# A change to a kernel

A Trainium2 kernel in raw Bass. Each change is traced through the code before it is run; then its result is given, and at the end why.

## The inputs

The reference program's inputs, by name, type and shape:

~~~text
L0_attn_hidden_states: float32 [8, 512, 128]
L0_attn_norm_w: float32 [128]
L0_attn_in_proj_w: float32 [128, 5152]
L0_attn_conv_w: float32 [3072, 4]
L0_attn_conv_b: float32 [3072]
L0_attn_dt_bias: float32 [32]
L0_attn_A_log: float32 [32]
L0_attn_D: float32 [32]
L0_attn_gate_norm_w: float32 [2048]
L0_attn_out_proj_w: float32 [2048, 128]
L0_ffn_ln1_g: float32 [128]
L0_ffn_ln1_b: float32 [128]
L0_ffn_w1: float32 [512, 128]
L0_ffn_b1: float32 [512]
L0_ffn_ln2_g: float32 [512]
L0_ffn_ln2_b: float32 [512]
L0_ffn_w2: float32 [128, 512]
L0_ffn_b2: float32 [128]
~~~

## The kernel

This version passes the check below. Parts that the changes do not touch are left out, as marked.

~~~python
from contextlib import ExitStack
import concourse.bass as bass
from concourse import mybir
F32 = mybir.dt.float32
F32R = mybir.dt.float32r
BF16 = mybir.dt.bfloat16
ALU = mybir.AluOpType
ACT = mybir.ActivationFunctionType
AX_X = mybir.AxisListType.X
P = 128
NB, S, DM = 8, 512, 128
H, HP, G, NS, KW = 32, 64, 8, 64, 4
DI = H * HP
CH = S // P
NCH = NB * CH
UNITS, R = G // 2, 4
SLOTS = UNITS * R
TILES = 10
CONVS = 6
HID = 512
HT = HID // P
EPS = 1e-5
Z0, X0, B0, C0, DT0 = 0, DI, 2 * DI, 2 * DI + G * NS, 2 * DI + 2 * G * NS
DPROJ = DT0 + H
PLAN = [[0, 1], [2, 3], [4], [5]]
CONV_ORDER = [(q, t) for q in range(UNITS) for r in range(R) for t in PLAN[r]]
NCONV = len(CONV_ORDER)
def tap_numbers():
    found, n = {}, 0
    for q in range(UNITS):
        for r in range(R):
            for shift in range(1, KW):
                for t in PLAN[r]:
                    found[q, t, shift] = n
                    n += 1
    return found
TAP = tap_numbers()
NTAP = len(TAP)
LAG_SSD, LAG_STATE, LAG_Y = 4, 5, 6
XN_SLOT = 8
def back(b, n, lag):
    m = n - lag
    while m < 0:
        b, m = b - 1, m + SLOTS
    if isinstance(b, int) and not 0 <= b < NB:
        return None
    return b, m
def following(b):
    return None if isinstance(b, int) and b + 1 >= NB else b + 1
def misc_plan():
    plan = []
    for q in range(UNITS):
        for r in range(R):
            n = 4 * q + r
            if r == 0:
                plan += [(n, "cb", LAG_SSD, 0), (n, "cb", LAG_SSD, 1), (n, "bt", LAG_SSD, 0)]
            plan.append((n, "s", LAG_STATE, 0))
            plan.append((n, "xt", LAG_SSD, 0))
            if r == 2:
                plan.append((n, "var", 10, 0))
            if r == 3:
                plan.append((n, "rbc", 11, 0))
            if (q, r) == (3, 0):
                plan.append((n, "xo", 16, 0))
            if n == XN_SLOT:
                plan.append((n, "xn", 0, 0))
    return plan
MISC = misc_plan()
PROJ = [(4 * q + r, t) for q in range(UNITS) for r in range(R) for t in PLAN[r] + ["z"]]
assert len(PROJ) % 2 == 0
def proj_position(n, t):
    return PROJ.index((n, t))
assert len(MISC) % 2 == 0
def build(nc, hid_in, norm_w, in_w, conv_w, conv_b, dt_bias, a_log, d_skip, gnorm_w, out_w,
          ln1_g, ln1_b, w1, b1, ln2_g, ln2_b, w2, b2, out):
    ctx = ExitStack()
    with ctx:
        def sb(name, shape, dt=F32):
            return ctx.enter_context(nc.sbuf_tensor(name, shape, dt))
        def pb(name, shape, dt=F32):
            return ctx.enter_context(nc.psum_tensor(name, shape, dt))
        def sem(name):
            return ctx.enter_context(nc.semaphore(name))
        ident4 = sb("ident4", [P, S])
        ident = ident4[:, 0:P]
        ident_b = sb("ident_b", [P, P], BF16)
        sel = sb("sel", [96, SLOTS, 2 * P], BF16)
        blockones = sb("blockones", [P, 2])
        neghalf = sb("neghalf", [P, 8])
        inv_dm = sb("inv_dm", [P, 8])
        eps_c = sb("eps_c", [P, 8])
# ... lines 92 to 98 left out
        cw = sb("cw", [P, UNITS, CONVS, KW])
        cb_bias = sb("cb_bias", [P, UNITS, CONVS])
        dskip = sb("dskip", [P, SLOTS])
# ... lines 102 to 112 left out
        xn_dram = nc.dram_tensor("xn_scratch", (P, NCH, DM), F32, kind="Internal").ap()
        res_dram = nc.dram_tensor("residual_scratch", (P, NCH, DM), F32, kind="Internal").ap()
        x1_dram = nc.dram_tensor("x1_scratch", (P, NCH, DM), F32, kind="Internal").ap()
# ... lines 116 to 119 left out
        conv = sb("conv", [P, 4, S])
        bt = sb("bt", [P, CH, P])
        chan = sb("chan", [P, 2 * CONVS - 1, S])
        gate = sb("gate", [P, R, S])
# ... lines 124 to 126 left out
        cdec = sb("cdec", [P, 4, S])
        pend = sb("pend", [P, 4, CH])
        xw = sb("xw", [P, 2, CH - 1, P])
        hpk = sb("hpk", [P, 2, CH - 1, NS])
        hbd = sb("hbd", [P, 2, CH - 1, P])
        gated = sb("gated", [P, 2, R, S])
        sq = sb("sq", [P, S])
        ssum = sb("ssum", [P, S])
        vtok = sb("vtok", [P, 2 * CH])
        rtok = sb("rtok", [P, 2 * CH])
        rexp = sb("rexp", [P, CH, 2, HP])
        rbs = sb("rbs", [P, S])
        ocm = rexp[:, :, :, :].rearrange("p c a d -> p (c a d)")
        def xn_of(ring, b):
            return ring[:, bass.ds(b % 2, 1), :].rearrange("p a s -> p (a s)")
        def chan_of(q, t):
            return 0 if t == 0 else 1 + (CONVS - 1) * (q % 2) + t - 1
        bank = [pb(f"bank{i}", [P, S]) for i in range(8)]
        proj_bank, bc_bank, misc_bank, y_bank, out_bank = bank[0:2], bank[2:4], bank[4:6], bank[6], bank[7]
# ... lines 146 to 190 left out
        proj_ready = sem("proj_ready")
        z_ready = sem("z_ready")
# ... lines 193 to 201 left out
        acc_init = sem("acc_init")
        tap = sem("tap")
        silu_done = sem("silu_done")
        gate_done = sem("gate_done")
        cb_ready = sem("cb_ready")
        cb_copied = sem("cb_copied")
        bt_ready = sem("bt_ready")
        bt_copied = sem("bt_copied")
        xt_ready = sem("xt_ready")
        xdt_done = sem("xdt_done")
        xw_done = sem("xw_done")
        bc_ready = sem("bc_ready")
        scanned = sem("scanned")
        cdec_done = sem("cdec_done")
        pend_done = sem("pend_done")
        m_done = sem("m_done")
        s_ready = sem("s_ready")
        hstep = sem("hstep")
        hbd_done = sem("hbd_done")
        y_ready = sem("y_ready")
        skipped = sem("skipped")
        gated_done = sem("gated_done")
        sq_done = sem("sq_done")
        ssum_step = sem("ssum_step")
        var_ready = sem("var_ready")
        var_copied = sem("var_copied")
        rstd_step = sem("rstd_step")
        rexp_done = sem("rexp_done")
        rbc_ready = sem("rbc_ready")
        rbc_copied = sem("rbc_copied")
        normed = sem("normed")
        out_copied = sem("out_copied")
        xo_ready = sem("xo_ready")
# ... lines 235 to 237 left out
        out_step = sem("out_step")
# ... lines 239 to 266 left out
        def after(eng, s, per, b, i):
            if isinstance(b, int) and b * per + i + 1 <= 0:
                return
            eng.wait_ge(s, b * per + (i + 1))
        def raw_t(i):
            return work[:, 1024 * i:1024 * i + 1024].rearrange("p (c d) -> p c d", d=DM)
# ... lines 273 to 292 left out
        def tile_sources(q):
            found = []
            bsrc = raw_w2[:, P * q:P * q + P]
            csrc = raw_w2[:, G * NS + P * q:G * NS + P * q + P]
            found.append((0, (bsrc, lambda w: w[:, q, 0, :])))
            found.append((1, (csrc, lambda w: w[:, q, 1, :])))
            for t0, at in ((2, X0), (CONVS, Z0)):
                src = raw_w[:, at + 512 * q:at + 512 * q + 512].rearrange("p (a r d) -> p r a d", a=2, r=R)
                found.append((t0, (src, lambda w, t0=t0: w[:, q, t0:t0 + R, :].rearrange("p r (a d) -> p r a d", a=2))))
            return found
        NSMALL = 3 + 2 * UNITS * 4 + 4 + 4
        def misc_position(kind, n, k=0):
            return [j for j, x in enumerate(MISC) if x[0] == n and x[1] == kind][k]
        def misc_of(kind, n, k=0):
            return misc_bank[misc_position(kind, n, k) % 2][:, :]
# ... lines 308 to 348 left out
            def batch(b):
                if following(b) is not None:
                    sp.wait_ge(xnt_ready, b + 1)
                    sp.dma_start(xn_stage[:, :, :], xn_dram[:, bass.ds((b + 1) * CH, CH), :]).then_inc(staged, 16)
                if not (isinstance(b, int) and b == 0):
                    sp.wait_ge(x1_done, b)
                    sp.dma_start(x1_dram[:, bass.ds((b - 1) * CH, CH), :], r_stage[:, :, :]).then_inc(x1_stored, 16)
                    sp.wait_ge(x1_stored, b * 16)
                if not (isinstance(b, int) and b == NB):
                    sp.dma_start(r_stage[:, :, :], res_dram[:, bass.ds(b * CH, CH), :]).then_inc(res_loaded, 16)
# ... lines 359 to 430 left out
            def slot(b, n):
                q, r = divmod(n, R)
                ssd = back(b, n, LAG_SSD)
                if ssd is not None:
                    bb, m = ssd
                    mq, mr = divmod(m, R)
                    after(gp, xdt_done, SLOTS, bb, m)
                    after(gp, scanned, 2 * SLOTS, bb, 2 * m + 1)
                    after(gp, s_ready, SLOTS, bb, m - 2)
                    for a in range(2):
                        ldec = (lm[:, mr, a, :].rearrange("p (c i) -> p c i", c=CH)[:, 0:CH - 1, P - 1:P]
                                .broadcast_to([P, CH - 1, HP]))
                        gp.tensor_tensor(xw[:, mr % 2, :, HP * a:HP * a + HP],
                                         xdt[:, mr, :].rearrange("p (c d) -> p c d", c=CH)[:, 0:CH - 1, HP * a:HP * a + HP],
                                         ldec, ALU.mult).then_inc(xw_done, 1)
                    after(gp, cb_copied, 2 * UNITS, bb, 2 * mq + 1)
                    after(gp, xw_done, 2 * SLOTS, bb, 2 * m + 1)
                    gp.tensor_tensor(lm[:, mr, :, :], lm[:, mr, :, :], cbs[:, :, :], ALU.mult).then_inc(m_done, 1)
                yy = back(b, n, LAG_Y)
                if yy is not None and yy[1] % R > 0:
                    bb, m = yy
                    after(gp, sq_done, SLOTS, bb, m)
                    after(gp, ssum_step, 3 * UNITS, bb, 3 * (m // R) + m % R - 2)
                    gp.tensor_tensor(ssum[:, :], ssum[:, :], sq[:, :], ALU.add).then_inc(ssum_step, 1)
                if r == 2 and back(b, n, 10) is not None:
                    bb, m = back(b, n, 10)
                    v = m // R
                    after(gp, var_copied, UNITS, bb, v)
                    gp.tensor_tensor(rtok[:, :], vtok[:, :], neghalf[:, 0:2 * CH], ALU.pow).then_inc(rstd_step, 1)
                    after(gp, rstd_step, UNITS, bb, v)
                    after(gp, rbc_ready, UNITS, bb, v - 1)
                    if q == 3:
                        after(gp, xo_ready, 1, b, -1)
                    gp.tensor_tensor(rexp[:, :, :, :].rearrange("p c a d -> p (c a) d"),
                                     rtok[:, :].unsqueeze(2).broadcast_to([P, 2 * CH, HP]),
                                     one_c[:, :].unsqueeze(2).broadcast_to([P, 2 * CH, HP]), ALU.mult).then_inc(rexp_done, 1)
                if r == 3 and back(b, n, 11) is not None:
                    bb, m = back(b, n, 11)
                    v = m // R
                    after(gp, rbc_copied, UNITS, bb, v)
                    after(gp, sq_done, SLOTS, bb, 4 * v + 3)
                    for k in range(R):
                        gp.tensor_tensor(gated[:, v % 2, k, :], gated[:, v % 2, k, :], rbs[:, :], ALU.mult).then_inc(normed, 1)
# ... lines 474 to 487 left out
        def _(act):
# ... lines 489 to 491 left out
            act.wait_ge(w_norm, 1)
            act.activation(wdt_hi[:, :], raw_w2[:, DT0 - 4096:DT0 - 4096 + H], ACT.Copy).then_inc(w_split_dt, 1)
            act.wait_ge(w_norm, 2)
            for q in range(UNITS):
                for t0, src in tile_sources(q):
                    act.activation(src[1](w_hi), src[0], ACT.Copy).then_inc(whi, 1)
            for b in range(NB):
                act.wait_ge(xn_t, b + 1)
                if b >= 2:
                    act.wait_ge(dt_mm, b - 1)
                act.activation(xn_hi[:, b % 2, :], bank[b % 2][:, :], ACT.Copy).then_inc(xnhi, 1)
            act.wait_ge(dtstep_v, 2)
            act.activation(aexp[:, :, :], aexp[:, :, :], ACT.Exp).then_inc(dtstep_a, 1)
            act.wait_ge(dtstep_v, 4)
            act.activation(wk[1], wk[1], ACT.Exp, scale=-1.0).then_inc(dtstep_a, 1)
            act.wait_ge(dtstep_v, 20)
            act.activation(wk[4], wk[4], ACT.Exp, scale=-1.0).then_inc(dtstep_a, 1)
            for i in range(NB):
                act.wait_ge(da_t, i + 1)
                act.activation(da_parts[:, S * i:S * i + S], bank[i % 2][0:96, 0:S // 2].bitcast(BF16), ACT.Copy).then_inc(da_copied, 1)
            act.wait_ge(wo_loaded, 16 * 2 * UNITS)
            act.wait_ge(small_loaded, NSMALL * 16)
            for k in range(SLOTS):
                act.activation(w_out[:, k, :], w_out[:, k, :], ACT.Copy, scale=gnw[:, k:k + 1]).then_inc(wo_scaled, 1)
            act.wait_ge(pr_split, 5)
            act.wait_ge(res_stored, 64)
            act.wait_ge(xnt_ready, 1)
            act.activation(xn_hi[:, 0, :], bank[6][:, :], ACT.Copy).then_inc(hi_done, 1)
            def slot(b, n):
                q, r = divmod(n, R)
                real = not (isinstance(b, int) and b == NB)
                prev = back(b, n, 1)
                if prev is not None:
                    bb, m = prev
                    pq, prr = divmod(m, R)
                    for t in PLAN[prr]:
# ... lines 528 to 534 left out
                        else:
                            after(act, skipped, SLOTS, bb, 4 * (pq - 2) + t - 2)
                        act.activation(chan[:, chan_of(pq, t), :], conv[:, i % 4, :], ACT.Silu).then_inc(silu_done, 1)
                if real:
                    for t in PLAN[r]:
                        ci = CONV_ORDER.index((q, t))
                        after(act, proj_ready, NCONV, b, ci)
                        act.activation(conv[:, ci % 4, :], proj_bank[proj_position(n, t) % 2][:, :], ACT.Identity,
                                       scale=cw[:, q, t, KW - 1:KW], bias=cb_bias[:, q, t:t + 1]).then_inc(acc_init, 1)
                ssd = back(b, n, LAG_SSD)
                if ssd is not None and r == 0:
                    bb, m = ssd
                    v = m // R
                    for a in range(2):
                        after(act, cb_ready, 2 * UNITS, bb, 2 * v + a)
                        after(act, m_done, SLOTS, bb, m - 1)
                        act.activation(cbs[:, a, :], misc_of("cb", n, a), ACT.Copy).then_inc(cb_copied, 1)
                    after(act, bt_ready, UNITS, bb, v)
                    after(act, s_ready, SLOTS, bb, m - 1)
                    act.activation(bt[:, :, :], misc_of("bt", n).rearrange("p (c d) -> p c d", c=CH), ACT.Copy).then_inc(bt_copied, 1)
                if n == XN_SLOT and following(b) is not None:
                    after(act, xnt_ready, 1, b, 1)
                    act.activation(xn_of(xn_hi, following(b)), misc_of("xn", n), ACT.Copy).then_inc(hi_done, 1)
                st = back(b, n, LAG_STATE)
                if st is not None:
                    bb, m = st
                    after(act, hstep, 3 * SLOTS, bb, 3 * m + 2)
                    after(act, y_ready, SLOTS, bb, m - 2)
                    for a in range(2):
                        half = slice(HP * a, HP * a + HP)
                        act.activation(hbd[half, m % 2, :, half], hpk[half, m % 2, :, :], ACT.Copy).then_inc(hbd_done, 1)
                yy = back(b, n, LAG_Y)
                if yy is not None:
                    bb, m = yy
# ... lines 569 to 574 left out
                    else:
                        after(act, ssum_step, 3 * UNITS, bb, 3 * v + m % R - 2)
                        dst = sq[:, :]
                    act.activation(dst, gated[:, v % 2, m % R, :], ACT.Square).then_inc(sq_done, 1)
                if ssd is not None:
                    bb, m = ssd
                    after(act, z_ready, SLOTS, bb, m)
                    after(act, gated_done, SLOTS, bb, m - 4)
                    act.activation(gate[:, m % R, :], proj_bank[proj_position(n, "z") % 2][:, :], ACT.Silu).then_inc(gate_done, 1)
                if r == 3 and back(b, n, 11) is not None:
                    bb, m = back(b, n, 11)
                    v = m // R
                    after(act, rbc_ready, UNITS, bb, v)
                    after(act, normed, SLOTS, bb, 4 * v - 1)
                    act.activation(rbs[:, :], misc_of("rbc", n), ACT.Copy).then_inc(rbc_copied, 1)
                if (q, r) == (2, 3) and back(b, n, 16) is not None:
                    bb, _ = back(b, n, 16)
                    after(act, out_step, SLOTS, bb, SLOTS - 1)
                    after(act, xo_ready, 1, bb, -1)
                    act.activation(ocm[:, :], out_bank[:, :], ACT.Copy).then_inc(out_copied, 1)
            for n in range(SLOTS):
                slot(0, n)
            with act.Fori(1, NB - 1) as b:
# ... lines 598 to 606 left out
            for k in range(2):
                act.wait_ge(q_t, k + 1)
                act.activation((w1t, w2t)[k], bank[1 + k][:, :], ACT.Copy).then_inc(q_copied, 1)
            with act.Fori(0, NB) as b:
                act.wait_ge(f_cent, b + 1)
                act.activation(fsq, fd, ACT.Square).then_inc(f_sq, 1)
                act.wait_ge(f_t, b + 1)
                act.activation(fxt, bank[0][:, :], ACT.Identity, scale=fg1[:, :], bias=fb1[:, :]).then_inc(f_tcopy, 1)
                for c in range(CH):
                    act.wait_ge(f_h, b * CH + (c + 1))
                    act.activation(fge[:, c, :], fh[:, c, :], ACT.Gelu).then_inc(f_gelu, 1)
                for t in range(HT):
                    act.wait_ge(f_nt, b * HT + (t + 1))
                    act.activation(fnt[:, t, :], bank[3 + t % 2][:, :], ACT.Identity, scale=fg2[:, t:t + 1],
                                   bias=fb2[:, t:t + 1]).then_inc(f_ntcopy, 1)
        @block.vector
        def _(dve):
            V = nc.vector
            dve.wait_ge(x_loaded, 64)
            for i in range(4):
                V.tensor_reduce(stat[:, 8 * i:8 * i + 8], xg[i], AX_X, ALU.add).then_inc(mean_sum, 1)
            dve.wait_ge(mean_sum, 4)
            V.tensor_scalar(stat[:, 32:64], stat[:, 0:32], 1.0 / DM, None, ALU.mult).then_inc(mean_sum, 1)
# ... lines 630 to 634 left out
            for i in range(4):
                dve.wait_ge(sqd, i + 1)
                V.tensor_reduce(stat[:, 64 + 8 * i:72 + 8 * i], raw_t(i), AX_X, ALU.add).then_inc(sq_sum, 1)
            dve.wait_ge(w_loaded, 32)
            dve.wait_ge(small_loaded, NSMALL * 16)
# ... lines 640 to 663 left out
            def chain(ins):
                nonlocal step
                step += 1
                ins.then_inc(dtstep_v, 1)
                dve.wait_ge(dtstep_v, step)
# ... lines 669 to 711 left out
            for i in range(NB):
                dve.wait_ge(pr_t, i + 1)
                for c in range(CH):
                    at = S * i + P * c
                    V.tensor_tensor_scan(prod[:, at:at + P], bank[2 + i % 2][0:H, P * c:P * c + P], zeros[:, :], 1.0,
                                         ALU.mult, ALU.add).then_inc(pr_scan, 1)
            dve.wait_ge(pr_scan, NCH)
            res = work[0:H, 0:4096]
# ... lines 720 to 732 left out
            def slot(b, n):
# ... lines 734 to 736 left out
                if ssd is not None:
# ... lines 738 to 740 left out
                    for a in range(2):
                        after(dve, bc_ready, 3 * SLOTS, bb, 3 * m + a)
                        V.tensor_tensor_scan(lm[:, mr, a, :], bc_bank[(3 * m + a) % 2][:, :], ident4[:, :], 0.0,
                                             ALU.mult, ALU.add).then_inc(scanned, 1)
                if real:
                    for shift in range(1, KW):
                        for t in PLAN[r]:
# ... lines 748 to 752 left out
                            V.scalar_tensor_tensor(out=conv[:, ci % 4, shift:S], in0=proj_bank[i % 2][:, 0:S - shift],
                                                   scalar=cw[:, q, t, KW - 1 - shift:KW - shift],
                                                   in1=conv[:, ci % 4, shift:S], op0=ALU.mult, op1=ALU.add).then_inc(tap, 1)
                if ssd is not None:
                    bb, m = ssd
                    mr = m % R
                    after(dve, bc_ready, 3 * SLOTS, bb, 3 * m + 2)
                    pbank = bc_bank[(3 * m + 2) % 2]
                    V.tensor_copy(pend[:, mr, :].unsqueeze(2),
                                  pbank[:, :].rearrange("p (c i) -> p c i", c=CH)[:, :, P - 1:P]).then_inc(pend_done, 1)
                    V.tensor_tensor(cdec[:, mr, :], pbank[:, :], chan[:, chan_of(mq, 1), :], ALU.mult).then_inc(cdec_done, 1)
                yy = back(b, n, LAG_Y)
                if yy is not None:
                    bb, m = yy
                    v, mr = divmod(m, R)
                    after(dve, y_ready, SLOTS, bb, m)
                    after(dve, out_step, SLOTS, bb, m - 8)
                    V.scalar_tensor_tensor(out=gated[:, v % 2, mr, :], in0=chan[:, chan_of(v, 2 + mr), :],
                                           scalar=dskip[:, m:m + 1], in1=y_bank[:, :],
                                           op0=ALU.mult, op1=ALU.add).then_inc(skipped, 1)
                    after(dve, gate_done, SLOTS, bb, m)
                    after(dve, skipped, SLOTS, bb, m)
                    V.tensor_tensor(gated[:, v % 2, mr, :], gated[:, v % 2, mr, :], gate[:, mr, :],
                                    ALU.mult).then_inc(gated_done, 1)
                if ssd is not None:
                    bb, m = ssd
                    mr = m % R
                    after(dve, xt_ready, SLOTS, bb, m)
                    dt_b = (dt_all[:, bass.ds(bb * CH, CH), 8 * mq + mr:8 * mq + mr + 5:4]
                            .unsqueeze(3).broadcast_to([P, CH, 2, HP]))
# ... lines 783 to 786 left out
                if st is not None:
# ... lines 788 to 790 left out
                    sbank = misc_of("s", n)
                    V.tensor_copy(hpk[:, m % 2, 0, :], sbank[:, 0:NS]).then_inc(hstep, 1)
                    after(dve, pend_done, SLOTS, bb, m)
                    for c in range(1, CH - 1):
                        after(dve, hstep, 3 * SLOTS, bb, 3 * m + c - 1)
                        V.scalar_tensor_tensor(out=hpk[:, m % 2, c, :], in0=hpk[:, m % 2, c - 1, :],
                                               scalar=pend[:, m % R, c:c + 1], in1=sbank[:, NS * c:NS * c + NS],
                                               op0=ALU.mult, op1=ALU.add).then_inc(hstep, 1)
                if r == 2 and back(b, n, 10) is not None:
                    bb, m = back(b, n, 10)
                    v = m // R
                    after(dve, var_ready, UNITS, bb, v)
                    after(dve, rstd_step, UNITS, bb, v - 1)
                    V.tensor_scalar(vtok[:, :], misc_of("var", n)[:, 0:2 * CH], 1.0 / (DI // G), EPS, ALU.mult, ALU.add).then_inc(var_copied, 1)
                if n == XN_SLOT and following(b) is not None:
                    after(dve, hi_done, 1, b, 1)
                    V.tensor_tensor(xn_of(xn_lo, following(b)), misc_of("xn", n), xn_of(xn_hi, following(b)).bitcast(F32),
                                    ALU.subtract).then_inc(lo_done, 1)
                if (q, r) == (3, 0) and back(b, n, 16) is not None:
# ... lines 810 to 812 left out
                    xs = r_stage[:, :, :]
                    V.tensor_tensor(xs, misc_of("xo", n).rearrange("p (c d) -> p c d", d=DM), xs, ALU.add).then_inc(x1_done, 1)
            for n in range(SLOTS):
                slot(0, n)
# ... lines 817 to 824 left out
            def qchain(ins):
                nonlocal qn
                qn += 1
                ins.then_inc(q_step, 1)
                dve.wait_ge(q_step, qn)
# ... lines 830 to 835 left out
            MAGIC = 1.5 * 2.0 ** 23
# ... lines 837 to 844 left out
            with dve.Fori(0, NB) as b:
                xs = x1_all[:, bass.ds(b * CH, CH), :]
                V.tensor_reduce(fst[:, 0:4], xs, AX_X, ALU.add).then_inc(f_msum, 1)
                dve.wait_ge(f_msum, 2 * b + 1)
                V.tensor_scalar(fst[:, 24:28], fst[:, 0:4], 1.0 / DM, None, ALU.mult).then_inc(f_msum, 1)
# ... lines 850 to 880 left out
        def _(pe):
            MM, TR = nc.tensor.matmul, nc.tensor.transpose
            pe.wait_ge(consts, 26)
            pe.wait_ge(w_split_dt, 2)
            def dt_products(b):
                pe.wait_ge(xnlo, b + 1)
                for c in range(CH):
                    dst = bank[2 + b // 4][:, H * (CH * (b % 4) + c):H * (CH * (b % 4) + c + 1)]
                    tok = slice(P * c, P * c + P)
                    MM(dst, xn_hi[:, b % 2, tok], wdt_hi[:, :], start=True, stop=False)
                    MM(dst, xn_lo[:, b % 2, tok], wdt_hi[:, :], start=False, stop=False)
                    last = MM(dst, xn_hi[:, b % 2, tok], wdt_lo[:, :], start=False, stop=True)
                last.then_inc(dt_mm, 1)
# ... lines 894 to 924 left out
            def misc_free(b, n, kind, k=0):
                at = misc_position(kind, n, k)
                bb = b
                while True:
                    at -= 2
                    if at < 0:
                        at, bb = at + len(MISC), bb - 1
                        if isinstance(bb, int) and bb < 0:
                            return
                    pn, pkind, lag, pk = MISC[at]
                    who = back(bb, pn, lag) if pkind != "xn" else following(bb)
                    if who is not None:
                        break
                if pkind == "xn":
                    after(pe, lo_done, 1, who, 0)
                    return
                wb, wm = who
                if pkind == "cb":
                    after(pe, cb_copied, 2 * UNITS, wb, 2 * (wm // R) + pk)
                elif pkind == "bt":
                    after(pe, bt_copied, UNITS, wb, wm // R)
                elif pkind == "xt":
                    after(pe, xdt_done, SLOTS, wb, wm)
                elif pkind == "s":
                    after(pe, hstep, 3 * SLOTS, wb, 3 * wm + 2)
                elif pkind == "var":
                    after(pe, var_copied, UNITS, wb, wm // R)
                elif pkind == "rbc":
                    after(pe, rbc_copied, UNITS, wb, wm // R)
                elif pkind == "xo":
                    after(pe, x1_done, 1, wb, 0)
# ... lines 956 to 971 left out
            def transpose_xn(src, dst):
                for c in range(CH):
                    last = TR(dst[:, P * c:P * c + P], src[:, c, :], ident)
                last.then_inc(xnt_ready, 1)
            transpose_xn(xc[0], bank[6])
            def project(b, n, t, who):
                q = n // R
                i = proj_position(n, t)
                proj_free(b, i)
                bb, m = who
                out_b = proj_bank[i % 2][:, :]
                tile = (m // R, CONVS + m % R) if t == "z" else (q, t)
                wh, wl = w_hi[:, tile[0], tile[1], :], w_lo[:, tile[0], tile[1], :]
                if t == 0 and q == 0:
                    after(pe, lo_done, 1, b, 0)
                hi, lo = xn_of(xn_hi, bb), xn_of(xn_lo, bb)
                MM(out_b, wh, hi, start=True, stop=False)
                MM(out_b, wh, lo, start=False, stop=False)
                MM(out_b, wl, hi, start=False, stop=True).then_inc(z_ready if t == "z" else proj_ready, 1)
            def spread(bb, m, k):
                i = 3 * m + k
                pm, pk = divmod(i - 2, 3)
                if pk < 2:
                    after(pe, scanned, 2 * SLOTS, bb, 2 * pm + pk)
                else:
                    after(pe, cdec_done, SLOTS, bb, pm)
                first = (0, P, HP)[k]
                MM(bc_bank[i % 2][:, :], sel[:, m, first:first + P], (pr_parts if k == 2 else da_parts)[:, bass.ds(bb * S, S)],
                   start=True, stop=True).then_inc(bc_ready, 1)
            def slot(b, n):
                q, r = divmod(n, R)
                real = not (isinstance(b, int) and b == NB)
                ssd = back(b, n, LAG_SSD)
                if real:
                    for t in PLAN[r]:
                        project(b, n, t, (b, n))
                if ssd is not None:
                    spread(*ssd, 2)
                yy = back(b, n, LAG_Y)
                if yy is not None:
# ... lines 1012 to 1017 left out
                    for c in range(CH):
# ... lines 1019 to 1021 left out
                        for a in range(2):
                            half = slice(HP * a, HP * a + HP)
                            last = MM(y_bank[half, tok], xdt[:, mr, P * c + HP * a:P * c + HP * a + HP], lm[:, mr, a, tok],
                                      start=(c == 0), stop=True)
                    last.then_inc(y_ready, 1)
                if ssd is not None and r == 0:
                    bb, m = ssd
                    v = m // R
                    after(pe, silu_done, NCONV, bb, CONV_ORDER.index((v, 1)))
                    for a in range(2):
                        half = slice(HP * a, HP * a + HP)
                        misc_free(b, n, "cb", a)
                        for c in range(CH):
                            tok = slice(P * c, P * c + P)
                            last = MM(misc_of("cb", n, a)[:, tok], chan[half, 0, tok], chan[half, chan_of(v, 1), tok],
                                      start=True, stop=True)
                        last.then_inc(cb_ready, 1)
                    misc_free(b, n, "bt")
                    for c in range(CH):
                        last = TR(misc_of("bt", n)[:, P * c:P * c + P], chan[:, 0, P * c:P * c + P], ident)
                    last.then_inc(bt_ready, 1)
                st = back(b, n, LAG_STATE)
                if st is not None:
                    bb, m = st
                    after(pe, xw_done, 2 * SLOTS, bb, 2 * m + 1)
                    after(pe, bt_copied, UNITS, bb, m // R)
                    misc_free(b, n, "s")
                    for a in range(2):
                        half = slice(HP * a, HP * a + HP)
                        for c in range(CH - 1):
                            last = MM(misc_of("s", n)[half, NS * c:NS * c + NS], bt[:, c, half], xw[:, m % 2, c, half],
                                      start=True, stop=True)
                    last.then_inc(s_ready, 1)
                if ssd is not None:
                    bb, m = ssd
                    mq, mr = divmod(m, R)
                    after(pe, silu_done, NCONV, bb, CONV_ORDER.index((mq, 2 + mr)))
                    misc_free(b, n, "xt")
                    for c in range(CH):
                        last = TR(misc_of("xt", n)[:, P * c:P * c + P], chan[:, chan_of(mq, 2 + mr), P * c:P * c + P], ident)
                    last.then_inc(xt_ready, 1)
                if r == 2 and back(b, n, 10) is not None:
                    bb, m = back(b, n, 10)
                    v = m // R
                    after(pe, ssum_step, 3 * UNITS, bb, 3 * v + 2)
                    misc_free(b, n, "var")
                    for c in range(CH):
                        last = MM(misc_of("var", n)[:, 2 * c:2 * c + 2], ssum[:, P * c:P * c + P], blockones[:, :], start=True, stop=True)
                    last.then_inc(var_ready, 1)
                if r == 3 and back(b, n, 11) is not None:
                    bb, m = back(b, n, 11)
                    v = m // R
                    after(pe, rexp_done, UNITS, bb, v)
                    misc_free(b, n, "rbc")
                    for c in range(CH):
                        last = TR(misc_of("rbc", n)[:, P * c:P * c + P], rexp[:, c, :, :].rearrange("p a d -> p (a d)"), ident)
                    last.then_inc(rbc_ready, 1)
                if ssd is not None:
                    project(b, n, "z", ssd)
                if back(b, n, 12) is not None:
# ... lines 1082 to 1085 left out
                    last = MM(out_bank[:, :], w_out[:, m, :], gated[:, (m // R) % 2, m % R, :], start=(m == 0), stop=(m == SLOTS - 1))
                    last.then_inc(out_step, 1)
                if n == XN_SLOT and following(b) is not None:
                    pe.wait_ge(staged, b * 16 + 16)
                    misc_free(b, n, "xn")
                    transpose_xn(xn_stage, misc_of("xn", n))
                if (q, r) == (3, 0) and back(b, n, 16) is not None:
# ... lines 1093 to 1095 left out
                    for c in range(CH):
                        last = TR(misc_of("xo", n)[:, P * c:P * c + P], ocm[:, P * c:P * c + P], ident)
                    last.then_inc(xo_ready, 1)
                if back(b, n + 1, LAG_SSD) is not None:
                    for k in range(2):
# ... lines 1101 to 1110 left out
            pe.wait_ge(q_ones, 1)
            MM(bank[0][:, 0:2], ones, qs[:, 0:2], start=True, stop=True).then_inc(q_tot, 1)
            for k in range(2):
                pe.wait_ge(q_step, 9 + 6 * k)
# ... lines 1115 to 1141 left out
_INS = ["L0_attn_hidden_states", "L0_attn_norm_w", "L0_attn_in_proj_w", "L0_attn_conv_w", "L0_attn_conv_b",
# ... lines 1143 to 1145 left out
def kernel(**inputs):
# ... lines 1147 to 1151 left out
    for name in _INS:
        a = _np.ascontiguousarray(inputs[name])
        arrays[f"in_{name}"] = a
        args.append(nc.dram_tensor(f"in_{name}", a.shape, mybir.dt.from_np(a.dtype), kind="ExternalInput").ap())
    out = nc.dram_tensor("out_tokens", (NB, S, DM), F32, kind="ExternalOutput").ap()
# ... lines 1157 to 1160 left out
~~~

## The check

Each version is built for the chip and then run in the instruction-level simulator with its race detector on. The run must end, and the outputs must be finite and agree with the reference within bounds. A version can fail by a data race, a semaphore race, a deadlock, NaN or inf, wrong values, a read of memory that it has not written, or a refusal by the build. The simulator fills memory that was never written with NaN and refuses most reads of bytes that still belong to an earlier tile.

## Change 1, to the kernel above

~~~diff
--- before.py
+++ after.py
@@ -52,14 +52,14 @@
     for q in range(UNITS):
         for r in range(R):
             n = 4 * q + r
-            if r == 0:
-                plan += [(n, "cb", LAG_SSD, 0), (n, "cb", LAG_SSD, 1), (n, "bt", LAG_SSD, 0)]
-            plan.append((n, "s", LAG_STATE, 0))
-            plan.append((n, "xt", LAG_SSD, 0))
             if r == 2:
                 plan.append((n, "var", 10, 0))
             if r == 3:
                 plan.append((n, "rbc", 11, 0))
+            if r == 0:
+                plan += [(n, "cb", LAG_SSD, 0), (n, "cb", LAG_SSD, 1), (n, "bt", LAG_SSD, 0)]
+            plan.append((n, "xt", LAG_SSD, 0))
+            plan.append((n, "s", LAG_STATE, 0))
             if (q, r) == (3, 0):
                 plan.append((n, "xo", 16, 0))
             if n == XN_SLOT:
@@ -520,6 +520,13 @@
             def slot(b, n):
                 q, r = divmod(n, R)
                 real = not (isinstance(b, int) and b == NB)
+                if real:
+                    for t in PLAN[r]:
+                        ci = CONV_ORDER.index((q, t))
+                        after(act, proj_ready, NCONV, b, ci)
+                        after(act, silu_done, NCONV, b, ci - 4)
+                        act.activation(conv[:, ci % 4, :], proj_bank[proj_position(n, t) % 2][:, :], ACT.Identity,
+                                       scale=cw[:, q, t, KW - 1:KW], bias=cb_bias[:, q, t:t + 1]).then_inc(acc_init, 1)
                 prev = back(b, n, 1)
                 if prev is not None:
                     bb, m = prev
@@ -535,12 +542,14 @@
                         else:
                             after(act, skipped, SLOTS, bb, 4 * (pq - 2) + t - 2)
                         act.activation(chan[:, chan_of(pq, t), :], conv[:, i % 4, :], ACT.Silu).then_inc(silu_done, 1)
-                if real:
-                    for t in PLAN[r]:
-                        ci = CONV_ORDER.index((q, t))
-                        after(act, proj_ready, NCONV, b, ci)
-                        act.activation(conv[:, ci % 4, :], proj_bank[proj_position(n, t) % 2][:, :], ACT.Identity,
-                                       scale=cw[:, q, t, KW - 1:KW], bias=cb_bias[:, q, t:t + 1]).then_inc(acc_init, 1)
+                st = back(b, n, LAG_STATE + 1)
+                if st is not None:
+                    bb, m = st
+                    after(act, hstep, 3 * SLOTS, bb, 3 * m + 2)
+                    after(act, y_ready, SLOTS, bb, m - 2)
+                    for a in range(2):
+                        half = slice(HP * a, HP * a + HP)
+                        act.activation(hbd[half, m % 2, :, half], hpk[half, m % 2, :, :], ACT.Copy).then_inc(hbd_done, 1)
                 ssd = back(b, n, LAG_SSD)
                 if ssd is not None and r == 0:
                     bb, m = ssd
@@ -552,17 +561,32 @@
                     after(act, bt_ready, UNITS, bb, v)
                     after(act, s_ready, SLOTS, bb, m - 1)
                     act.activation(bt[:, :, :], misc_of("bt", n).rearrange("p (c d) -> p c d", c=CH), ACT.Copy).then_inc(bt_copied, 1)
+                if r == 2 and back(b, n, 10) is not None:
+                    bb, m = back(b, n, 10)
+                    v = m // R
+                    after(act, var_ready, UNITS, bb, v)
+                    after(act, rstd_step, UNITS, bb, v - 1)
+                    act.activation(vtok[:, :], misc_of("var", n)[:, 0:2 * CH], ACT.Identity, scale=1.0 / (DI // G),
+                                   bias=eps_c[:, 0:1]).then_inc(var_copied, 1)
+                if r == 3 and back(b, n, 11) is not None:
+                    bb, m = back(b, n, 11)
+                    v = m // R
+                    after(act, rbc_ready, UNITS, bb, v)
+                    after(act, normed, SLOTS, bb, 4 * v - 1)
+                    act.activation(rbs[:, :], misc_of("rbc", n), ACT.Copy).then_inc(rbc_copied, 1)
                 if n == XN_SLOT and following(b) is not None:
                     after(act, xnt_ready, 1, b, 1)
                     act.activation(xn_of(xn_hi, following(b)), misc_of("xn", n), ACT.Copy).then_inc(hi_done, 1)
-                st = back(b, n, LAG_STATE)
-                if st is not None:
-                    bb, m = st
-                    after(act, hstep, 3 * SLOTS, bb, 3 * m + 2)
-                    after(act, y_ready, SLOTS, bb, m - 2)
-                    for a in range(2):
-                        half = slice(HP * a, HP * a + HP)
-                        act.activation(hbd[half, m % 2, :, half], hpk[half, m % 2, :, :], ACT.Copy).then_inc(hbd_done, 1)
+                if (q, r) == (2, 3) and back(b, n, 16) is not None:
+                    bb, _ = back(b, n, 16)
+                    after(act, out_step, SLOTS, bb, SLOTS - 1)
+                    after(act, xo_ready, 1, bb, -1)
+                    act.activation(ocm[:, :], out_bank[:, :], ACT.Copy).then_inc(out_copied, 1)
+                if ssd is not None:
+                    bb, m = ssd
+                    after(act, z_ready, SLOTS, bb, m)
+                    after(act, gated_done, SLOTS, bb, m - 4)
+                    act.activation(gate[:, m % R, :], proj_bank[proj_position(n, "z") % 2][:, :], ACT.Silu).then_inc(gate_done, 1)
                 yy = back(b, n, LAG_Y)
                 if yy is not None:
                     bb, m = yy
@@ -576,22 +600,6 @@
                         after(act, ssum_step, 3 * UNITS, bb, 3 * v + m % R - 2)
                         dst = sq[:, :]
                     act.activation(dst, gated[:, v % 2, m % R, :], ACT.Square).then_inc(sq_done, 1)
-                if ssd is not None:
-                    bb, m = ssd
-                    after(act, z_ready, SLOTS, bb, m)
-                    after(act, gated_done, SLOTS, bb, m - 4)
-                    act.activation(gate[:, m % R, :], proj_bank[proj_position(n, "z") % 2][:, :], ACT.Silu).then_inc(gate_done, 1)
-                if r == 3 and back(b, n, 11) is not None:
-                    bb, m = back(b, n, 11)
-                    v = m // R
-                    after(act, rbc_ready, UNITS, bb, v)
-                    after(act, normed, SLOTS, bb, 4 * v - 1)
-                    act.activation(rbs[:, :], misc_of("rbc", n), ACT.Copy).then_inc(rbc_copied, 1)
-                if (q, r) == (2, 3) and back(b, n, 16) is not None:
-                    bb, _ = back(b, n, 16)
-                    after(act, out_step, SLOTS, bb, SLOTS - 1)
-                    after(act, xo_ready, 1, bb, -1)
-                    act.activation(ocm[:, :], out_bank[:, :], ACT.Copy).then_inc(out_copied, 1)
             for n in range(SLOTS):
                 slot(0, n)
             with act.Fori(1, NB - 1) as b:
@@ -756,27 +764,6 @@
                 if ssd is not None:
                     bb, m = ssd
                     mr = m % R
-                    after(dve, bc_ready, 3 * SLOTS, bb, 3 * m + 2)
-                    pbank = bc_bank[(3 * m + 2) % 2]
-                    V.tensor_copy(pend[:, mr, :].unsqueeze(2),
-                                  pbank[:, :].rearrange("p (c i) -> p c i", c=CH)[:, :, P - 1:P]).then_inc(pend_done, 1)
-                    V.tensor_tensor(cdec[:, mr, :], pbank[:, :], chan[:, chan_of(mq, 1), :], ALU.mult).then_inc(cdec_done, 1)
-                yy = back(b, n, LAG_Y)
-                if yy is not None:
-                    bb, m = yy
-                    v, mr = divmod(m, R)
-                    after(dve, y_ready, SLOTS, bb, m)
-                    after(dve, out_step, SLOTS, bb, m - 8)
-                    V.scalar_tensor_tensor(out=gated[:, v % 2, mr, :], in0=chan[:, chan_of(v, 2 + mr), :],
-                                           scalar=dskip[:, m:m + 1], in1=y_bank[:, :],
-                                           op0=ALU.mult, op1=ALU.add).then_inc(skipped, 1)
-                    after(dve, gate_done, SLOTS, bb, m)
-                    after(dve, skipped, SLOTS, bb, m)
-                    V.tensor_tensor(gated[:, v % 2, mr, :], gated[:, v % 2, mr, :], gate[:, mr, :],
-                                    ALU.mult).then_inc(gated_done, 1)
-                if ssd is not None:
-                    bb, m = ssd
-                    mr = m % R
                     after(dve, xt_ready, SLOTS, bb, m)
                     dt_b = (dt_all[:, bass.ds(bb * CH, CH), 8 * mq + mr:8 * mq + mr + 5:4]
                             .unsqueeze(3).broadcast_to([P, CH, 2, HP]))
@@ -796,12 +783,27 @@
                         V.scalar_tensor_tensor(out=hpk[:, m % 2, c, :], in0=hpk[:, m % 2, c - 1, :],
                                                scalar=pend[:, m % R, c:c + 1], in1=sbank[:, NS * c:NS * c + NS],
                                                op0=ALU.mult, op1=ALU.add).then_inc(hstep, 1)
-                if r == 2 and back(b, n, 10) is not None:
-                    bb, m = back(b, n, 10)
-                    v = m // R
-                    after(dve, var_ready, UNITS, bb, v)
-                    after(dve, rstd_step, UNITS, bb, v - 1)
-                    V.tensor_scalar(vtok[:, :], misc_of("var", n)[:, 0:2 * CH], 1.0 / (DI // G), EPS, ALU.mult, ALU.add).then_inc(var_copied, 1)
+                if ssd is not None:
+                    bb, m = ssd
+                    mr = m % R
+                    after(dve, bc_ready, 3 * SLOTS, bb, 3 * m + 2)
+                    pbank = bc_bank[(3 * m + 2) % 2]
+                    V.tensor_copy(pend[:, mr, :].unsqueeze(2),
+                                  pbank[:, :].rearrange("p (c i) -> p c i", c=CH)[:, :, P - 1:P]).then_inc(pend_done, 1)
+                    V.tensor_tensor(cdec[:, mr, :], pbank[:, :], chan[:, chan_of(mq, 1), :], ALU.mult).then_inc(cdec_done, 1)
+                yy = back(b, n, LAG_Y)
+                if yy is not None:
+                    bb, m = yy
+                    v, mr = divmod(m, R)
+                    after(dve, y_ready, SLOTS, bb, m)
+                    after(dve, out_step, SLOTS, bb, m - 8)
+                    V.scalar_tensor_tensor(out=gated[:, v % 2, mr, :], in0=chan[:, chan_of(v, 2 + mr), :],
+                                           scalar=dskip[:, m:m + 1], in1=y_bank[:, :],
+                                           op0=ALU.mult, op1=ALU.add).then_inc(skipped, 1)
+                    after(dve, gate_done, SLOTS, bb, m)
+                    after(dve, skipped, SLOTS, bb, m)
+                    V.tensor_tensor(gated[:, v % 2, mr, :], gated[:, v % 2, mr, :], gate[:, mr, :],
+                                    ALU.mult).then_inc(gated_done, 1)
                 if n == XN_SLOT and following(b) is not None:
                     after(dve, hi_done, 1, b, 1)
                     V.tensor_tensor(xn_of(xn_lo, following(b)), misc_of("xn", n), xn_of(xn_hi, following(b)).bitcast(F32),
@@ -1005,6 +1007,58 @@
                 if real:
                     for t in PLAN[r]:
                         project(b, n, t, (b, n))
+                if r == 2 and back(b, n, 10) is not None:
+                    bb, m = back(b, n, 10)
+                    v = m // R
+                    after(pe, ssum_step, 3 * UNITS, bb, 3 * v + 2)
+                    misc_free(b, n, "var")
+                    for c in range(CH):
+                        last = MM(misc_of("var", n)[:, 2 * c:2 * c + 2], ssum[:, P * c:P * c + P], blockones[:, :], start=True, stop=True)
+                    last.then_inc(var_ready, 1)
+                if r == 3 and back(b, n, 11) is not None:
+                    bb, m = back(b, n, 11)
+                    v = m // R
+                    after(pe, rexp_done, UNITS, bb, v)
+                    misc_free(b, n, "rbc")
+                    for c in range(CH):
+                        last = TR(misc_of("rbc", n)[:, P * c:P * c + P], rexp[:, c, :, :].rearrange("p a d -> p (a d)"), ident)
+                    last.then_inc(rbc_ready, 1)
+                if ssd is not None and r == 0:
+                    bb, m = ssd
+                    v = m // R
+                    after(pe, silu_done, NCONV, bb, CONV_ORDER.index((v, 1)))
+                    for a in range(2):
+                        half = slice(HP * a, HP * a + HP)
+                        misc_free(b, n, "cb", a)
+                        for c in range(CH):
+                            tok = slice(P * c, P * c + P)
+                            last = MM(misc_of("cb", n, a)[:, tok], chan[half, 0, tok], chan[half, chan_of(v, 1), tok],
+                                      start=True, stop=True)
+                        last.then_inc(cb_ready, 1)
+                    misc_free(b, n, "bt")
+                    for c in range(CH):
+                        last = TR(misc_of("bt", n)[:, P * c:P * c + P], chan[:, 0, P * c:P * c + P], ident)
+                    last.then_inc(bt_ready, 1)
+                if ssd is not None:
+                    bb, m = ssd
+                    mq, mr = divmod(m, R)
+                    after(pe, silu_done, NCONV, bb, CONV_ORDER.index((mq, 2 + mr)))
+                    misc_free(b, n, "xt")
+                    for c in range(CH):
+                        last = TR(misc_of("xt", n)[:, P * c:P * c + P], chan[:, chan_of(mq, 2 + mr), P * c:P * c + P], ident)
+                    last.then_inc(xt_ready, 1)
+                st = back(b, n, LAG_STATE)
+                if st is not None:
+                    bb, m = st
+                    after(pe, xw_done, 2 * SLOTS, bb, 2 * m + 1)
+                    after(pe, bt_copied, UNITS, bb, m // R)
+                    misc_free(b, n, "s")
+                    for a in range(2):
+                        half = slice(HP * a, HP * a + HP)
+                        for c in range(CH - 1):
+                            last = MM(misc_of("s", n)[half, NS * c:NS * c + NS], bt[:, c, half], xw[:, m % 2, c, half],
+                                      start=True, stop=True)
+                    last.then_inc(s_ready, 1)
                 if ssd is not None:
                     spread(*ssd, 2)
                 yy = back(b, n, LAG_Y)
@@ -1024,58 +1078,6 @@
                             last = MM(y_bank[half, tok], xdt[:, mr, P * c + HP * a:P * c + HP * a + HP], lm[:, mr, a, tok],
                                       start=(c == 0), stop=True)
                     last.then_inc(y_ready, 1)
-                if ssd is not None and r == 0:
-                    bb, m = ssd
-                    v = m // R
-                    after(pe, silu_done, NCONV, bb, CONV_ORDER.index((v, 1)))
-                    for a in range(2):
-                        half = slice(HP * a, HP * a + HP)
-                        misc_free(b, n, "cb", a)
-                        for c in range(CH):
-                            tok = slice(P * c, P * c + P)
-                            last = MM(misc_of("cb", n, a)[:, tok], chan[half, 0, tok], chan[half, chan_of(v, 1), tok],
-                                      start=True, stop=True)
-                        last.then_inc(cb_ready, 1)
-                    misc_free(b, n, "bt")
-                    for c in range(CH):
-                        last = TR(misc_of("bt", n)[:, P * c:P * c + P], chan[:, 0, P * c:P * c + P], ident)
-                    last.then_inc(bt_ready, 1)
-                st = back(b, n, LAG_STATE)
-                if st is not None:
-                    bb, m = st
-                    after(pe, xw_done, 2 * SLOTS, bb, 2 * m + 1)
-                    after(pe, bt_copied, UNITS, bb, m // R)
-                    misc_free(b, n, "s")
-                    for a in range(2):
-                        half = slice(HP * a, HP * a + HP)
-                        for c in range(CH - 1):
-                            last = MM(misc_of("s", n)[half, NS * c:NS * c + NS], bt[:, c, half], xw[:, m % 2, c, half],
-                                      start=True, stop=True)
-                    last.then_inc(s_ready, 1)
-                if ssd is not None:
-                    bb, m = ssd
-                    mq, mr = divmod(m, R)
-                    after(pe, silu_done, NCONV, bb, CONV_ORDER.index((mq, 2 + mr)))
-                    misc_free(b, n, "xt")
-                    for c in range(CH):
-                        last = TR(misc_of("xt", n)[:, P * c:P * c + P], chan[:, chan_of(mq, 2 + mr), P * c:P * c + P], ident)
-                    last.then_inc(xt_ready, 1)
-                if r == 2 and back(b, n, 10) is not None:
-                    bb, m = back(b, n, 10)
-                    v = m // R
-                    after(pe, ssum_step, 3 * UNITS, bb, 3 * v + 2)
-                    misc_free(b, n, "var")
-                    for c in range(CH):
-                        last = MM(misc_of("var", n)[:, 2 * c:2 * c + 2], ssum[:, P * c:P * c + P], blockones[:, :], start=True, stop=True)
-                    last.then_inc(var_ready, 1)
-                if r == 3 and back(b, n, 11) is not None:
-                    bb, m = back(b, n, 11)
-                    v = m // R
-                    after(pe, rexp_done, UNITS, bb, v)
-                    misc_free(b, n, "rbc")
-                    for c in range(CH):
-                        last = TR(misc_of("rbc", n)[:, P * c:P * c + P], rexp[:, c, :, :].rearrange("p a d -> p (a d)"), ident)
-                    last.then_inc(rbc_ready, 1)
                 if ssd is not None:
                     project(b, n, "z", ssd)
                 if back(b, n, 12) is not None:
~~~

### Trace

1. Hunks in order.
 - `misc_plan`: per-slot order becomes var/rbc, cb, cb, bt, xt, s, xo, xn (was cb, cb, bt, s, xt, var/rbc). This alters the parity of `misc_bank` and the predecessors in `misc_free`.
 - ACT: `acc_init` moves before the previous slot's Silu, with a new wait on `silu_done` ci-4 (`conv` ring of 4).
 - ACT: the hbd copy moves earlier in the slot, at LAG_STATE+1. The var copy arrives from DVE, with `eps_c` as bias and `vtok` as output. The rbc, out and gate copies move before the Square.
 - DVE: pend/cdec and skipped/gated move after xdt and hstep; the var `tensor_scalar` is removed.
 - PE: var, rbc, cb, bt, xt, s now come before `spread(*ssd, 2)` and y.

2. Conv ring: could the early `acc_init` wait for a Silu issued later in the same ACT slot? At r=0, ci=6q and 6q+1 need Silu 6q-4 and 6q-3 (tiles 2, 3), issued in slot r=2 of unit q-1. At r=1, ci=6q+3 needs 6q-1 (tile 5), whose Silu ran in slot r=0. At r=2, 6q+4 needs 6q, issued in r=1. At r=3, 6q+5 needs 6q+1, issued in r=1. Every needed Silu precedes its wait on the queue, and the added `after(act, silu_done, NCONV, b, ci - 4)` orders the overwrite.

3. hbd: copy m now sits in slot m+6, the slot of y for m. ACT needs hstep 3m+2, issued by DVE in slot m+5, and `y_ready` m-2, issued by PE in slot m+4. Both are earlier. The PE wait for hbd is among left-out lines (slot). No cycle arises from the shift itself.

4. var on ACT: `misc_of("var", n)[:, 0:2 * CH]` is a PSUM read into SBUF `vtok`, with scale an immediate and bias a [P,1] column. This is legal for ScalarE. It keeps the waits `var_ready` v and `rstd_step` v-1 that left DVE. The fill of `eps_c` is in left-out lines (kernel), so its value is not shown.

5. Does PE issue match MISC? PE in a slot runs var or rbc, then cb0, cb1, bt, xt, s, and later xn or xo. The plan has the same order; xn is at n=8 and xo at n=12, so they never share a slot. The length is unchanged. Parity is consistent.

6. What does each tenant now wait for? `misc_free` steps `at -= 2`. In r=2: var waits xt of the previous slot, xt waits the previous s, s waits var. In r=3: s waits rbc. The ACT var copy needs only `var_ready` and an older `rstd_step`; the rbc copy needs `rbc_ready` and normed 4v-1. These do not need s of the same slot, so r=2 and r=3 close.

7. In r=0 the order is cb0, cb1, bt, xt, s. Two before s is bt, where before the change it was cb1. So s in slot n waits for `after(pe, bt_copied, UNITS, wb, wm // R)` with (wb, wm) = back(b, n, 4): the bt copy of the same slot. What does that copy wait for? `after(act, s_ready, SLOTS, bb, m - 1)` with m = n-4, that is s of n-5. The s that PE issues in slot n has LAG_STATE = 5: exactly n-5.

8. Numbers, batch 0. Slot 4: m=0, so the ACT wait is `0*16 + (-1) + 1 <= 0` and returns; back(0, 4, 5) is None, so no s is issued. Slots 5, 6, 7 issue s for m=0, 1, 2, so `s_ready` reaches 3. Slot 8: PE issues cb0, cb1, bt (v=1), xt for m=4, then reaches s for m=3. `misc_free(0, 8, "s")` finds bt at n=8, who=(0, 4), and demands `bt_copied` >= 2. ACT in slot 8 copies both cb, then for bt waits `bt_ready` >= 2, which is met, and `s_ready` >= 4. Only s for m=3 gives the fourth increment. PE holds for ACT and ACT holds for PE.

9. Can anything else raise either count? `s_ready` is incremented only after the s matmuls, and `bt_copied` only by this copy; no other increment is printed. The wait on `s_ready` is also a true need: s for m=3 reads the old `bt`, so the new `bt` may not be written first.

10. Remaining places. DVE in slot n: hstep m=n-5 uses pend of the previous slot, and cdec needs `bc_ready` from `spread(..., 2)`, which PE places after s. The end-of-slot spread waits for this cdec later on PE. That chain is acyclic but stalls behind slot 8.

11. Weighing: no conflict was found in slots 0 to 7. The cycle in slot 8 of batch 0 is fixed by queue order and semaphore counts, so it holds on every schedule. The forecast is that the run stops in the first batch, PE waiting on `bt_copied` and ACT on `s_ready`.

Verdict before the run: it deadlocks (chance of passing: 2 in 100).

### Result

The version deadlocked.

~~~text
DeadlockException: Deadlock detected!
simulate(): machine quiescent with 33 timeline(s) still parked — deadlock:
  Core 0: ACT waits for PE, PE waits for ACT.
  The program has branches, so an instruction said to be still to come may never run.
  Core 0: ACT is stuck at I-1343 (Activation, kernel.py:563): s_ready (Sem157) is 3 and must be >= 4. PE I-5529 (Matmult, kernel.py:1059) would add 1, but comes 5 instr
~~~

## Trying a fix

Step 7 of the trace found this fault, and step 8 its numbers. The message's ACT line is the bt copy held at `s_ready` 3 of 4; the missing increment is PE's s in slot 8. The message is cut there. A repair must put `bt` behind `s`, so `s` inherits `cb` 1.

~~~diff
--- before.py
+++ after.py
@@ -58,7 +58,9 @@
                 plan.append((n, "rbc", 11, 0))
             if r == 0:
-                plan += [(n, "cb", LAG_SSD, 0), (n, "cb", LAG_SSD, 1), (n, "bt", LAG_SSD, 0)]
+                plan += [(n, "cb", LAG_SSD, 0), (n, "cb", LAG_SSD, 1)]
             plan.append((n, "xt", LAG_SSD, 0))
             plan.append((n, "s", LAG_STATE, 0))
+            if r == 0:
+                plan.append((n, "bt", LAG_SSD, 0))
             if (q, r) == (3, 0):
                 plan.append((n, "xo", 16, 0))
@@ -1036,8 +1038,4 @@
                                       start=True, stop=True)
                         last.then_inc(cb_ready, 1)
-                    misc_free(b, n, "bt")
-                    for c in range(CH):
-                        last = TR(misc_of("bt", n)[:, P * c:P * c + P], chan[:, 0, P * c:P * c + P], ident)
-                    last.then_inc(bt_ready, 1)
                 if ssd is not None:
                     bb, m = ssd
@@ -1060,4 +1058,9 @@
                                       start=True, stop=True)
                     last.then_inc(s_ready, 1)
+                if ssd is not None and r == 0:
+                    misc_free(b, n, "bt")
+                    for c in range(CH):
+                        last = TR(misc_of("bt", n)[:, P * c:P * c + P], chan[:, 0, P * c:P * c + P], ident)
+                    last.then_inc(bt_ready, 1)
                 if ssd is not None:
                     spread(*ssd, 2)
~~~

In slot 8 `s` now waits for the second `cb` copy and `bt` for `xdt_done` of the same slot; neither needs the `bt` copy, so ACT finds `s_ready` at 4. `xt` still precedes `s`, and plan and PE order agree with the length unchanged. The risks are the left-out fill of `eps_c`, left-out waits on ACT and DVE, and whether a left-out line rebinds `mq` before `cdec`. They look smaller than the closed cycle. Chance of passing: 84 in 100.

The patched version passed the check.

The pass confirms that the new order of `xt`, `s`, `bt` removes the cycle under the check; the patched version was not run on a chip. The try said that a repair must put `bt` behind `s`; that is too strict. By the printed waits the order cb, cb, `xt`, `bt`, `s` would remove the cycle as well (not run): `s` would then wait for `xdt_done` and not for the bt copy. It cures the fault, since PE issues the `s` that ACT's bt copy needs first. It gives up the early bt transpose, which now stands behind `s` and waits on `xdt_done` of its slot. The forecast left `eps_c` and `mq` to left-out lines; neither fails the check.

## Why change 1 failed

The rule comes from the code: `misc_free` makes a tenant of `misc_bank` wait for the evacuation of the one two places before it, so that evacuation may not wait, directly or through other waits, for the new tenant's own result or for anything that PE issues after it. Before the change the r=0 order was cb, cb, bt, s, xt: `s` followed the second cb in its bank, and stood ahead of nothing that its own wait needed.

A chip would hang too (not run): the rule comes from the code's own waits, and the Trainium skill's PSUM page has ScalarE strict FIFO and MATMULs in program order.

The trace in hindsight. The forecast was right, by the true cause. Steps 7 and 8 decided it, and their values (`s_ready` 3 against 4, `bt_copied` 2) agree on recount; the message shows the `s_ready` pair. The conv ring in step 2, the shifts in step 3 and the r=2 and r=3 tenants in step 6 also hold on recount. The result settles that ACT stops on `s_ready`; what PE waits on follows from the code. Steps 3 and 4 left the hbd wait on PE and the fill of `eps_c` to left-out lines; the patched version keeps both changes and passed, so neither fails the check there.

To carry over. When work that shares rotating PSUM banks is reordered, recompute each tenant's predecessor at the bank distance, and check that the predecessor's evacuation does not wait, directly or through other waits, for the new tenant's result or for work queued behind it.
